# A change to a kernel

A Trainium2 kernel in raw Bass. Each change is traced through the code before it is run; then its result is given, and at the end why.

## The inputs

From the reference program:

~~~python
kernel_name = 'mk_sandwich_d2_jaxref_r4_773f9b'
~~~

The reference program's inputs, by name, type and shape:

~~~text
L0_attn_hidden_states: float32 [4, 512, 512]
L0_attn_in_proj_w: float32 [1024, 512]
L0_attn_gate_proj_w: float32 [1024, 512]
L0_attn_out_proj_w: float32 [512, 1024]
L0_attn_conv_weight: float32 [1024, 4]
L0_attn_conv_bias: float32 [1024]
L0_attn_dt_w: float32 [16, 64]
L0_attn_dt_b: float32 [16]
L0_attn_A_log: float32 [16, 64]
L0_attn_B: float32 [16, 64]
L0_attn_C: float32 [16, 64]
L0_attn_D: float32 [16, 64]
L0_ffn_gate_weight: float32 [8, 512]
L0_ffn_gate_up_weights: float32 [8, 704, 512]
L0_ffn_down_weights: float32 [8, 512, 352]
L0_ffn_shared_gate_up: float32 [1408, 512]
L0_ffn_shared_down: float32 [512, 704]
L1_attn_Wq: float32 [512, 2048]
L1_attn_Wk: float32 [512, 2048]
L1_attn_Wv: float32 [512, 2048]
L1_attn_Wa: float32 [512, 16]
L1_attn_ba: float32 [16]
L1_attn_Wb: float32 [512, 16]
L1_attn_bb: float32 [16]
L1_attn_Wg: float32 [512, 2048]
L1_attn_Wo: float32 [2048, 512]
L1_attn_qcw: float32 [2048, 4]
L1_attn_qcb: float32 [2048]
L1_attn_kcw: float32 [2048, 4]
L1_attn_kcb: float32 [2048]
L1_attn_vcw: float32 [2048, 4]
L1_attn_vcb: float32 [2048]
L1_attn_ln_w: float32 [128]
L1_attn_ln_b: float32 [128]
L1_ffn_switch_w: float32 [8, 262144]
L1_ffn_switch_b: float32 [8]
L1_ffn_w1: float32 [8, 32, 32]
L1_ffn_b1: float32 [8, 32]
L1_ffn_w2: float32 [8, 32, 32]
L1_ffn_b2: float32 [8, 32]
L1_ffn_w3: float32 [512, 512]
L1_ffn_b3: float32 [512]
~~~

## The kernel

This version passes the check below. Parts that the changes do not touch are left out, as marked.

~~~python
from contextlib import ExitStack
import concourse.bass as bass
from concourse import mybir
from concourse.alu_op_type import AluOpType as ALU
ACT = mybir.ActivationFunctionType
AX = mybir.AxisListType
F32 = mybir.dt.float32
U32 = mybir.dt.uint32
I32 = mybir.dt.int32
P = 128
DM = 512
KD = DM // P
NB = 4
SEQ = 512
TPB = SEQ // P
NT = NB * TPB
# ... lines 17 to 26 left out
NH = 16
DH = 128
HG = 4
NG = NH // HG
# ... lines 31 to 37 left out
class Program:
    def __init__(self, nc, io):
        self.nc, self.io = nc, io
# ... lines 41 to 43 left out
    def sem(self, name):
        self.phase_sems.append(self.nc.alloc_semaphore(name=name))
        return self.phase_sems[-1]
# ... lines 47 to 56 left out
    def sb(self, stack, name, shape, dt=F32):
        return stack.enter_context(self.nc.sbuf_tensor(name, shape, dt))
    def ps(self, stack, name, shape, dt=F32):
        return stack.enter_context(self.nc.psum_tensor(name, shape, dt))
# ... lines 61 to 66 left out
    c["ident"] = pr.sb(stack, "ident", [P, P])
# ... lines 68 to 86 left out
def phase_ssm(pr, con, XT, s_gu0):
    nc, io = pr.nc, pr.io
# ... lines 89 to 92 left out
    with ExitStack() as st:
        sb = lambda n, s: pr.sb(st, "a_" + n, s)
        ps = lambda n, s: pr.ps(st, "a_ps_" + n, s)
        sem = lambda n: pr.sem("a_" + n)
# ... lines 97 to 114 left out
        x, yn = sb("x", [P, TPB, DM]), sb("yn", [P, TPB, DM])
        st_, mv = sb("st", [P, TPB, 6]), sb("mv", [P, TPB, 2])
# ... lines 117 to 121 left out
        turned = ps("tp", [P, KD, P])
# ... lines 123 to 134 left out
        decay_done = sem("decay_done")
# ... lines 136 to 512 left out
def top2(e, score, shape, t, route, start):
# ... lines 514 to 516 left out
    def after():
# ... lines 518 to 562 left out
        sb = lambda n, s, dt: pr.sb(stack, "route_" + n, s, dt)
# ... lines 564 to 567 left out
def phase_moe_shared(pr, con, XT, w_gu, gu_loaded, rt, s_gu0):
    nc, io = pr.nc, pr.io
    NF = NSH * len(FT)
    with ExitStack() as st:
        sb = lambda n, s, dt=F32: pr.sb(st, "b_" + n, s, dt)
        ps = lambda n, s: pr.ps(st, "b_ps_" + n, s)
        sem = lambda n: pr.sem("b_" + n)
# ... lines 575 to 597 left out
        logits, earlier, in_tile = as_tiles(y_ps[0]), as_tiles(y_ps[1]), as_tiles(y_ps[2])
        s_gu_loaded, s_dn_loaded = sem("s_gu_loaded"), sem("s_dn_loaded")
        rows_copied = sem("rows_copied")
# ... lines 601 to 676 left out
                for dst, mask in ((earlier, "before"), (in_tile, "ones")):
# ... lines 678 to 724 left out
        def _(e):
# ... lines 726 to 734 left out
            def copies(b):
                for c in range(TPB):
                    e.wait_ge(y_ready, TPB * b + c + TPB + 1)
                    e.wait_ge(y_stored[c % 2], 16 * (TPB // 2 * b + c // 2) + 16)
                    e.activation(y[c % 2][:, :], y_ps[c][:, :], ACT.Copy).then_inc(y_copied, 1)
# ... lines 740 to 743 left out
            e.activation(t["score"][:, :, :], t["score"][:, :, :], ACT.Exp).then_inc(route, 1)
# ... lines 745 to 751 left out
        def _(e):
# ... lines 753 to 769 left out
            def of_choice(dst, table, m):
                for k, one in enumerate(("one1", "one2")):
                    e.wait_ge(route, m)
                    e.tensor_tensor(t["rest"][:, :, :], t[one][:, :, :], table, ALU.mult).then_inc(route, 1)
                    e.wait_ge(route, m + 1)
                    e.tensor_reduce(dst[:, k, :], t["rest"][:, :, :], AX.X, ALU.add).then_inc(route, 1)
# ... lines 776 to 782 left out
            flat = lambda a: a[:, :, :].rearrange("p x n -> p (x n)")
            e.tensor_tensor_scan(flat(count_upto), flat(first_of_expert), flat(count), 0.0, ALU.mult, ALU.add).then_inc(route, 1)
            e.wait_ge(route, m + 2)
            e.tensor_tensor(count[:, :, :], count_upto[:, :, :], count[:, :, :], ALU.subtract).then_inc(route, 1)
# ... lines 787 to 792 left out
            e.tensor_tensor_scan(ends[:, :], con["ones"][:, 0:NE], tiles[:, :], 0.0, ALU.mult, ALU.add).then_inc(route, 1)
            e.wait_ge(route, m + 7)
            e.tensor_tensor(base[:, :], ends[:, :], tiles[:, :], ALU.subtract).then_inc(route, 1)
# ... lines 796 to 814 left out
            e.tensor_tensor_scan(tile_no[:, :], con["ones"][:, 0:NS], con["ones"][:, 0:NS], 0.0, ALU.mult, ALU.add).then_inc(route, 1)
            e.wait_ge(route, m + 6)
            e.tensor_tensor(passed[:, :, :], ends[:, 0:NE - 1].unsqueeze(1).to_broadcast([P, NS, NE - 1]),
                            tile_no[:, :].unsqueeze(2).to_broadcast([P, NS, NE - 1]), ALU.is_lt).then_inc(route, 1)
# ... lines 819 to 824 left out
def phase_moe_experts(pr, con, w_gu, gu_loaded, rt):
    nc, io = pr.nc, pr.io
    NF = len(FT)
    with ExitStack() as st:
        sb = lambda n, s, dt=F32: pr.sb(st, "x_" + n, s, dt)
        ps = lambda n, s: pr.ps(st, "x_ps_" + n, s)
        sem = lambda n: pr.sem("x_" + n)
# ... lines 832 to 873 left out
        def _(e):
            for s, k in ((xt_ready, 2), (act_done, 2), (y_copied, 2), (y_stored[0], 16), (y_stored[1], 16)):
                e.sem_inc(s, k)
            def gather(t, par, half):
                e.wait_ge(xt_ready, t + 1)
                stand(e, pr.waits_passed)
                e.tensor_copy(one_token[par][:, :], rt.token[:, bass.ds(t, 1)]).then_inc(copied, 1)
                e.wait_ge(copied, t + 1)
                stand(e, pr.waits_passed)
                e.indirect_dma_start(x[par][:, :], None, io["xn"].rearrange("b s d -> (b s) d"),
                                     bass.IndirectOffsetOnAxis(one_token[par][:, :], 0)).then_inc(x_loaded[par], 16)
# ... lines 885 to 923 left out
        def _(e):
            e.preload_act_table_set("silu_and_others")
            def copy_xT(t, par):
                e.wait_ge(xt_ready, t + 3)
                e.activation(xT[par][:, :, :], xt_ps[:, :, :], ACT.Copy).then_inc(xt_done, 1)
            def copy_y(t, par, half):
                e.wait_ge(y_ready, t + 1)
                e.wait_ge(y_stored[par], 16 * half + 16)
                e.activation(y[par][:, :], y_ps[par][:, :], ACT.Copy).then_inc(y_copied, 1)
# ... lines 933 to 952 left out
class DeltaInput:
    def __init__(self, pr, stack):
        sb = lambda n, s: pr.sb(stack, "c_" + n, s)
        self.w = {m: sb("w_" + m, [P, KD, HG * DH]) for m in "gkqv"}
        self.conv_t = [sb(f"conv_t{i}", [P, 3, HG, TAPS + 1]) for i in range(2)]
        self.heads = {m: sb(f"{m}T0", [P, HG, SEQ]) for m in "kq"}
# ... lines 959 to 964 left out
    def slot_out(n):
        return "kqv"[n % 3] if n < 11 else "kq"[(n + 1) % 2]
# ... lines 967 to 970 left out
def phase_moe_out(pr, con, XT, rt, tab, first):
    nc, io = pr.nc, pr.io
# ... lines 973 to 975 left out
    with ExitStack() as st:
        sb = lambda n, s, dt=F32: pr.sb(st, "o_" + n, s, dt)
        sem = lambda n: pr.sem("o_" + n)
        x = [sb(f"x{i}", [P, TPB, DM]) for i in range(2)]
        y, yn, xn = sb("y", [P, TPB, DM]), sb("yn", [P, TPB, DM]), sb("xn", [P, TPB, DM])
# ... lines 981 to 985 left out
        y_rs, x_rs = sb("y_rs", [P, TPB]), sb("x_rs", [P, TPB])
# ... lines 987 to 997 stand in the diff
        taps_loaded, ab_loaded = sem("taps_loaded"), sem("ab_loaded")
# ... lines 999 to 1003 left out
        turn_ready, xt_done = sem("turn_ready"), sem("xt_done")
# ... lines 1005 to 1010 stand in the diff
        @block.sync
        def _(e):
# ... lines 1013 to 1017 left out
            e.dma_start(bias[:, :], io["b_ab"].partition_broadcast(P)).then_inc(ab_loaded, 16)
# ... lines 1019 to 1023 left out
            for b in range(NB):
# ... lines 1025 to 1027 left out
                e.dma_start(io["xt_d"][b], XT[:, b, :, :]).then_inc(xt_stored, 16)
                if b + 2 < NB:
# ... lines 1030 to 1037 stand in the diff
                if b >= 2:
                    e.wait_ge(y_done, TPB * (b - 1))
                for c in range(TPB):
                    for k in range(2):
                        n = b * TPB + c
                        e.indirect_dma_start(picked[b % 2][k][:, c, :], None, io["y_slots"].rearrange("t p d -> (t p) d"),
                                             bass.IndirectOffsetOnAxis(rt.slot[:, k, n:n + 1], 0)).then_inc(picked_loaded[b % 2][c], 16)
            pr.clear_retired(e)
        @block.tensor
        def _(e):
            def turn(b):
                for c in range(TPB):
# ... lines 1050 to 1053 left out
                    for k in range(KD):
                        mm = e.transpose(turned[c % 2][:, k, :], xn[:, c, k * P:(k + 1) * P], con["ident"][:, :])
# ... lines 1056 to 1076 left out
            for b in range(NB):
# ... lines 1078 to 1083 left out
                    unit(0)
                if b < NB - 1:
# ... lines 1086 to 1096 stand in the diff
                e.wait_ge(mv_ready, TPB * (b + 1))
                e.activation(ln[:, :], mv[:, :, 1], ACT.Ln, bias=con["eps"][:, :]).then_inc(ln_done, 1)
                e.wait_ge(ln_done, b + 1)
                e.activation(rs[:, :], ln[:, :], ACT.Exp, scale=-0.5).then_inc(rstd, 1)
                e.wait_ge(rstd, b + 1)
                e.wait_ge(offset, b + 1)
                for c in range(TPB):
                    e.activation(dst[:, c, :], src[:, c, :], ACT.Identity, bias=nb[:, c:c + 1], scale=rs[:, c:c + 1]).then_inc(normed, 1)
            def scale_y(b):
                if b > 0:
                    e.wait_ge(x_new, TPB * b)
                scale(b, y, yn, y_means, y_mv, y_ln, y_rs, y_nb, y_ln_done, y_rstd, y_offset, y_normed)
# ... lines 1109 to 1112 left out
            def take_turned(b):
                for c in range(TPB):
                    e.wait_ge(turn_ready, b * TPB + c + 1)
                    e.activation(XT[:, b, :, c * P:(c + 1) * P], turned[c % 2][:, :, :], ACT.Copy).then_inc(xt_done, 1)
# ... lines 1117 to 1148 left out
            e.activation(soft[:, :, :], z[:, :, :], ACT.Abs).then_inc(soft_step, 1)
            e.wait_ge(soft_step, 1)
# ... lines 1151 to 1163 stand in the diff
        @block.vector
        def _(e):
            def means(b, src, ready, stats, st_, mv_ready, mv):
                for c in range(TPB):
                    ready(c)
                    e.bn_stats(st_[:, c, :], src[:, c, :]).then_inc(stats, 1)
# ... lines 1170 to 1187 left out
            def residual(b):
                offset(b, y_mv, y_rs, y_nb, y_rstd, y_offset)
                e.wait_ge(x_loaded[b % 2], 16 * (b // 2 + 1))
                for c in range(TPB):
                    e.wait_ge(y_normed, TPB * b + c + 1)
                    e.tensor_tensor(x[b % 2][:, c, :], x[b % 2][:, c, :], yn[:, c, :], ALU.add).then_inc(x_new, 1)
                means(b, x[b % 2], lambda c: e.wait_ge(x_new, TPB * b + c + 1), x_stats, x_st, x_means, x_mv)
            def taps(u):
                m, h = u // HG, u % HG
                e.wait_ge(tap_done, u + 1)
                for s in range(1, TAPS):
                    if s > 1:
                        e.wait_ge(conv_step, T1 * u + s - 1)
                    o = dest(u)[:, s:SEQ]
# ... lines 1202 to 1207 stand in the diff
            for b in range(1, NB):
                sums(b)
# ... lines 1210 to 1223 left out
            e.wait_ge(ab_loaded, 32)
            e.wait_ge(z_ready, NB)
# ... lines 1226 to 1235 stand in the diff
        w_gu = pr.sb(weights, "b_w_gu", [P, NE, KD, 2 * FE])
        gu_loaded = pr.sem("b_gu_loaded")
        phase_moe_shared(pr, con, XT, w_gu, gu_loaded, rt, s_gu0)
# ... lines 1239 to 1245 stand in the diff
    H4 = [P, HG, P]
    NR = NG * NB
    TAP_STEPS = TAPS - 1
    KEY_SCALE = DH ** -0.5
# ... lines 1250 to 1257 left out
    with ExitStack() as st:
        sb = lambda n, s: pr.sb(st, "c_" + n, s)
        ps = lambda n, s: pr.ps(st, "c_ps_" + n, s)
        sem = lambda n: pr.sem("c_" + n)
# ... lines 1262 to 1265 left out
        heads = [given.heads, {m: sb(f"{m}T1", [P, HG, SEQ]) for m in "kq"}]
# ... lines 1267 to 1275 stand in the diff
        kd = sb("kd", [P, TPB - 1, HG, DH])
        S = sb("S", [P, HG, DH])
# ... lines 1278 to 1290 left out
        pj = [ps(f"pj{i}", [P, SEQ]) for i in range(2)]
        kk_ps, kq_ps, d_ps, z_ps, r_ps, t_ps = (ps(k, [P, SEQ]) for k in ("kk", "kq", "d", "z", "r", "t"))
        by_head = lambda bank: bank[:, :].rearrange("p (h m) -> p h m", h=HG)
        kk, kq, d4, z4, r4, t4 = (by_head(x) for x in (kk_ps, kq_ps, d_ps, z_ps, r_ps, t_ps))
# ... lines 1295 to 1302 left out
        bank_of = [[pj[(s + u + (u > HG + 1)) % 2] for u in range(CONVS)] for s in range(2)]
# ... lines 1304 to 1309 stand in the diff
        ln_loaded = sem("ln_loaded")
# ... lines 1311 to 1324 stand in the diff
        T_turned, R_turned = sem("T_turned"), sem("R_turned")
        T_done, R_done = sem("T_done"), sem("R_done")
        kt_ready, kd_done, vt_ready, v_done = sem("kt_ready"), sem("kd_done"), sem("vt_ready"), sem("v_done")
# ... lines 1328 to 1331 left out
        qS_ready, qS_done = sem("qS_ready"), sem("qS_done")
# ... lines 1333 to 1339 left out
        ot_done = sem("ot_done")
        ot_stored = sem("ot_stored")
        wo_loaded, ahead_loaded = [sem(f"wo_loaded{g}") for g in range(NG)], [sem(f"ahead_loaded{n}") for n in range(AHEAD + 2)]
# ... lines 1343 to 1345 left out
        block = st.enter_context(nc.Block())
        def rounds(e, each, last):
            for r in range(NR - 1):
                each(r, r % 2, (r + 1) // 2)
            last(NR - 1, (NR - 1) % 2)
        after_first = lambda r: r > 0
        @block.sync
        def _(e):
            e.dma_start(ln_w[:, :], io["ln_w"].partition_broadcast(P)).then_inc(ln_loaded, 16)
            e.dma_start(ln_b[:, :], io["ln_b"].partition_broadcast(P)).then_inc(ln_loaded, 16)
# ... lines 1356 to 1359 left out
                e.sem_inc(w_ready[m], NB)
# ... lines 1361 to 1366 stand in the diff
            e.sem_inc(ct_loaded[0], 16)
# ... lines 1368 to 1370 left out
                w_here(m, 0)
# ... lines 1372 to 1377 stand in the diff
                    w_here("k", hg + 1)
                if r + 2 < NR:
# ... lines 1380 to 1382 left out
                if r % NB == NB - 1 and hg + 1 < NG:
# ... lines 1384 to 1396 left out
            e.wait_ge(gp_ready, TPB * (NR - 1))
            load_w_o(0)
            for g in range(1, NG):
                e.wait_ge(pj_ready, CONVS * (NR - 1) + HG * g)
                if g < NG - 1:
                    load_w_o(g)
            e.wait_ge(ot_stored, rounds_before(NR - NB + 1))
            e.wait_ge(Ae_ready, TPB * (NR - 1))
            load_ahead(0)
            load_w_o(NG - 1)
            load_ahead(1)
            e.wait_ge(vt_ready, TPB * NR)
            load_ahead(2)
            e.wait_ge(ot_stored, rounds_before(NR - NB + 2))
# ... lines 1411 to 1416 left out
        def _(e):
# ... lines 1418 to 1438 stand in the diff
                    e.tensor_scalar(gates[buf][:, c], gates[buf][:, c], 0.5, 0.5, ALU.mult, ALU.add).then_inc(g_done, 1)
            def gate_out(q, buf, c):
# ... lines 1441 to 1444 left out
                for i, (b, op) in enumerate(((over_heads(ln_w), ALU.mult), (over_heads(ln_b), ALU.add), (gates[buf][:, c], ALU.mult))):
                    if i > 0:
# ... lines 1447 to 1463 stand in the diff
                made = 0
                e.affine_select(out=upper_of[:, :], in_=con["ones"][:, 0:TPB], compare_op=ALU.is_ge, fill=0.0, base=-BH,
# ... lines 1466 to 1474 left out
                                    pattern=[[1, BB], [-2, BH]], channel_multiplier=0).then_inc(masks_made, 1)
# ... lines 1476 to 1485 stand in the diff
        @block.tensor
        def _(e):
            def unit(q, xb, u, halves_=(0, 1), xs_at=None, gates_before=True):
                for half in halves_:
                    if half == 0:
# ... lines 1491 to 1496 left out
                        elif u == HG + 1:
                            if gates_before:
                                e.wait_ge(A_done, TPB * q)
                        elif u in (HG + 2, HG + 3):
# ... lines 1501 to 1521 left out
            def out_part(n, of):
                for h in of:
                    if h == 0:
                        e.wait_ge(ahead_loaded[n], 16)
                        if n == 0:
                            e.wait_ge(conv_step, TAP_STEPS * (CONVS * (NR - 1) + CONVS + 1))
                        elif n < 3:
                            e.wait_ge(g_copied, TPB * (NR - 1) + HG - 2 + n)
# ... lines 1530 to 1537 left out
            def turn_out(q, c):
                n = q * TPB + c
                e.wait_ge(o_gated, 3 * n + 3)
                e.wait_ge(ot_done, n + 2)
                for h in range(HG):
                    mm = e.transpose(d4[:, h, :], o[:, c, h, :], con["ident"][:, :])
                mm.then_inc(ot_ready, 1)
            def a_round(r, buf, half, last=False):
                qT, kT, vT = (heads[buf][m] for m in "qkv")
                chunk = lambda a, h, c: a[:, h, c * P:(c + 1) * P]
                def next_unit(u, halves_=(0, 1)):
# ... lines 1549 to 1552 left out
                    for half_ in halves_:
                        h = v * HG + half_ * HG // 2
                        out_part(h // NH, range(h % NH, h % NH + HG // 2))
                e.wait_ge(silu_done, CONVS * r + 2 * HG + 4)
                for c in range(TPB):
                    n = r * TPB + c
                    if c > 0:
                        e.wait_ge(A_done, n)
                    elif after_first(r):
                        e.wait_ge(o_done, n)
                    for h in range(HG):
# ... lines 1564 to 1575 stand in the diff
                        gate_piece(r, buf, 0, last)
                    if c < TPB - 1:
                        if c > 0:
                            e.wait_ge(kd_done, r * (TPB - 1) + c)
                        for h in range(HG):
                            mm = e.transpose(r4[:, h, :], chunk(kT, h, c), con["ident"][:, :])
# ... lines 1582 to 1585 left out
                for c in range(TPB):
# ... lines 1587 to 1589 left out
                    for h in range(HG):
                        mm = e.transpose(t4[:, h, :], chunk(vT, h, c), con["ident"][:, :])
                    mm.then_inc(vt_ready, 1)
                    if c < 2:
                        gate_piece(r, buf, 2 + c, last)
                    elif c == 2:
# ... lines 1596 to 1601 stand in the diff
                                mm = e.matmul(z_block[b][down, c, h, :], negL[up, c, h, down], T[up, c, h, up], start=True, stop=True)
                                if c == TPB - 1 and h == HG - 1:
                                    mm.then_inc(zl_ready, 1)
                def r_blocks():
                    e.wait_ge(A_done, r * TPB + TPB)
                    e.wait_ge(kd_done, (r + 1) * (TPB - 1))
                    e.wait_ge(R_done, TPB * r + 2)
                    e.wait_ge(zl_done, 4 * r + 2)
                    for c in range(TPB):
                        for h in range(HG):
                            for b, (up, down) in enumerate(zip(even_of, odd_of)):
# ... lines 1613 to 1615 left out
                def turn_inverse(p):
# ... lines 1617 to 1621 left out
                    for c in (2 * p, 2 * p + 1):
                        for h in range(HG):
                            mm = e.transpose(t_pair[p][:, c % 2, h, :], R[upper_half, c, h, :], con["ident"][upper_half, upper_half])
# ... lines 1625 to 1707 left out
        def _(e):
# ... lines 1709 to 1722 left out
            def store(n, dst):
                e.wait_ge(ot_ready, n + 1)
                e.wait_ge(ot_stored, 16 * n + 16)
                e.activation(oT[:, :, :], d4, ACT.Copy).then_inc(ot_done, 1)
                e.wait_ge(ot_done, n + 3)
                e.dma_start(dst, oT[:, :, :]).then_inc(ot_stored, 16)
# ... lines 1729 to 1735 left out
            def keep(n):
                e.wait_ge(ahead_ready, n + 1)
                e.activation(given.kept_out(n), ahead_bank[n][:, :], ACT.Copy).then_inc(ahead_kept, 1)
            ot_round = io["ot_d"].rearrange("g b c p h m -> (g b) c p h m")
            def a_round(r, buf, half, last=False):
                next_tap = lambda u: None if last else tap(r + 1, 1 - buf, u, 16 * half + 16)
                next_silu = lambda u: None if last else silu(r + 1, 1 - buf, u)
                def store_before(c):
# ... lines 1744 to 1759 stand in the diff
                    for q in range(TPB):
                        on_q = slice(32 * q, 32 * q + 32)
                        e.activation(corners[on_q, c, :, :], negL[on_q, c, :, on_q], ACT.Copy).then_inc(corner_cut, 1)
# ... lines 1763 to 1765 left out
                if after_first(r):
# ... lines 1767 to 1770 left out
                for c in range(TPB - 1):
# ... lines 1772 to 1774 left out
                    e.activation(negv[:, c], t4, ACT.Copy, scale=-1.0).then_inc(v_done, 1)
                    if after_first(r):
# ... lines 1777 to 1779 left out
                e.activation(negv[:, TPB - 1], t4, ACT.Copy, scale=-1.0).then_inc(v_done, 1)
                if after_first(r):
# ... lines 1782 to 1784 left out
                def spread(dst, src, q, done):
                    on_q = slice(32 * q, 32 * q + 32)
                    e.activation(dst[on_q, :, :, on_q].rearrange("p c h m -> p (c h) m"),
                                 src[on_q].rearrange("p c h m -> p (c h) m"), ACT.Copy).then_inc(done, 1)
# ... lines 1789 to 1794 left out
                for b, (up, down) in enumerate(zip(even_of, odd_of)):
                    e.wait_ge(zl_ready, 4 * r + b + 1)
                    e.activation(Z[down, :, :, up], z_block[b][down], ACT.Copy).then_inc(zl_done, 1)
# ... lines 1798 to 1801 left out
                e.activation(R[even_of[1], :, :, odd_of[1]], r_block[1][even_of[1]], ACT.Copy).then_inc(rb_done, 1)
# ... lines 1803 to 1805 left out
                for p in range(PAIRS):
                    e.wait_ge(tl_ready, PAIRS * r + p + 1)
                    e.activation(T[upper_half, 2 * p:2 * p + 2, :, upper_half], t_pair[p][upper_half], ACT.Copy).then_inc(tl_done, 1)
                for p in range(PAIRS):
                    e.wait_ge(zl_ready, 4 * r + 3 + p)
                    e.activation(Z[lower_half, 2 * p:2 * p + 2, :, upper_half], z_pair[p][lower_half], ACT.Copy).then_inc(zl_done, 1)
# ... lines 1812 to 1815 left out
                for c in range(TPB):
                    n = r * TPB + c
                    e.wait_ge(err_ready, n + 1)
                    e.activation(err[:, :, :], z4, ACT.Copy, scale=-1.0).then_inc(err_done, 1)
# ... lines 1820 to 1840 left out
            e.wait_ge(ot_stored, 16 * NR * TPB + 16)
# ... lines 1842 to 1848 stand in the diff
                e.wait_ge(halves_made, 2)
# ... lines 1850 to 1854 left out
            def taps(q, buf, u, ct_at):
# ... lines 1856 to 1859 left out
                for s in range(1, TAPS):
                    if s > 1:
                        e.wait_ge(conv_step, (CONVS * q + u + 2) * TAP_STEPS + s - 1)
                    oc = conv[:, u % 4, s:SEQ]
                    e.scalar_tensor_tensor(oc, bank_of[buf][u][:, 0:SEQ - s], conv_t[buf][:, m, h, TAPS - 1 - s:TAPS - s], oc,
                                           ALU.mult, ALU.add).then_inc(conv_step, 1)
            def diagonal_inverse(r):
# ... lines 1867 to 1870 left out
                e.transpose(block_L[:, :, :], mats(corners[:, :, :, :]).unsqueeze(2).to_broadcast([P, BB, 2, NM])).then_inc(sub_step, 1)
                for i in range(BB - 1):
# ... lines 1873 to 1875 left out
                    e.tensor_tensor(t, block_L[:, i + 1:BB, i].unsqueeze(2).to_broadcast([P, n, k]),
                                    block_X[:, i, 0:k].unsqueeze(1).to_broadcast([P, n, k]), ALU.mult).then_inc(sub_step, 1)
# ... lines 1878 to 1916 left out
            def norm_part(q, c):
                if c == 0:
                    norm_mean(q)
                elif c == 1:
                    norm_guess(q)
                    norm_refine(q, (0,))
                elif c == 2:
                    norm_refine(q, (1, 2))
                    norm_offset(q)
            def a_round(r, buf, half, last=False):
# ... lines 1927 to 1943 stand in the diff
                        next_taps(c)
                if not after_first(r):
# ... lines 1946 to 1956 left out
                for c in range(TPB):
                    n, m = r * TPB + c, r * (TPB - 1) + c
                    oc = o[:, c]
                    if c > 0:
# ... lines 1961 to 1972 stand in the diff
                        if c == 0:
# ... lines 1974 to 1980 stand in the diff
                        if after_first(r):
                            e.wait_ge(ot_ready, (r - 1) * TPB + 1)
                        e.tensor_copy(oc, kk).then_inc(o_done, 1)
                    else:
                        e.wait_ge(qS_done, m)
                        e.tensor_tensor(oc, oc, kk, ALU.add).then_inc(o_done, 1)
# ... lines 1987 to 1990 left out
            def tail(r, buf):
# ... lines 1992 to 1995 left out
                for c in range(TPB):
# ... lines 1997 to 1999 left out
                    for i, (b, op) in enumerate(((over_heads(ln_w), ALU.mult), (over_heads(ln_b), ALU.add), (gates[buf][:, c], ALU.mult))):
# ... lines 2001 to 2004 left out
def phase_out(pr, con, XT, given):
    nc, io = pr.nc, pr.io
# ... lines 2007 to 2009 left out
    with ExitStack() as st:
        sb = lambda n, s: pr.sb(st, "d_" + n, s)
        ps = lambda n, s: pr.ps(st, "d_ps_" + n, s)
        sem = lambda n: pr.sem("d_" + n)
# ... lines 2014 to 2018 left out
        yn, xn = [sb(f"yn{i}", [P, DM]) for i in range(2)], [sb(f"xn{i}", [P, DM]) for i in range(2)]
# ... lines 2020 to 2041 left out
        turned = ps("tp", [P, KD, P])
# ... lines 2043 to 2047 left out
        bank = {n: ring[n - AHEAD] if n < AHEAD + 6 else yo[(n - AHEAD) % 2] for n in range(AHEAD, NT)}
# ... lines 2049 to 2069 left out
        def _(e):
# ... lines 2071 to 2097 left out
            for dst, name in ((w1, "w1"), (w2, "w2"), (b1, "b1"), (b2, "b2")):
                e.dma_start(dst[:], io[name]).then_inc(loaded, 16)
            e.dma_start(switch_b[:, :], io["switch_b"].partition_broadcast(P)).then_inc(loaded, 16)
            e.dma_start(b3[:, :], io["b3"].partition_broadcast(P)).then_inc(loaded, 16)
# ... lines 2102 to 2137 left out
        def _(e):
# ... lines 2139 to 2158 left out
            def route_logits(b):
# ... lines 2160 to 2162 left out
                e.matmul(l_ps[:, :, :], con["ones"][:, :], part[b % 2][:, :, :], start=True, stop=True).then_inc(logits_ready, 1)
# ... lines 2164 to 2230 left out
        def _(e):
            def take_turned(n):
                e.wait_ge(turn_ready, n + 1)
                e.activation(XT[:, n // TPB, :, n % TPB * P:(n % TPB + 1) * P], turned[:, :, :], ACT.Copy).then_inc(xt_done, 1)
            def scale(n, dst, src, means, mv, ln_done, ln, rstd, rs, offset, nb, normed):
# ... lines 2236 to 2238 left out
                e.activation(rs[:, :], ln[:, :], ACT.Exp, scale=-0.5).then_inc(rstd, 1)
                e.wait_ge(rstd, n + 1)
                e.wait_ge(offset, n + 1)
                e.activation(dst, src, ACT.Identity, bias=nb[:, 0:1], scale=rs[:, 0:1]).then_inc(normed, 1)
# ... lines 2243 to 2251 left out
            def exponentials(b):
                e.wait_ge(route, ROUTE_STEPS * b + ROUTE_FRONT)
                e.activation(t["score"][:, :, :], t["score"][:, :, :], ACT.Exp).then_inc(exp_done, 1)
# ... lines 2255 to 2290 left out
        def _(e):
            def statistics(n, src, stats, st_, means, mv):
                e.bn_stats(st_[:, :], src).then_inc(stats, 1)
# ... lines 2294 to 2311 left out
            def chunk(n):
# ... lines 2313 to 2320 left out
                e.tensor_tensor(xc, xc, yn[n % 2][:, :], ALU.add).then_inc(x_new, 1)
# ... lines 2322 to 2348 left out
            def choose(b):
                m = ROUTE_STEPS * b + ROUTE_BACK
                def pick(dst, table, of, step):
                    i = step // 2 % 2
                    e.wait_ge(route, step)
                    e.tensor_tensor(chosen[i][:, :, :], table[:, :, :], of.unsqueeze(1).to_broadcast([P, FH, NE]), ALU.mult).then_inc(route, 1)
                    e.wait_ge(route, step + 1)
                    e.tensor_reduce(dst, chosen[i][:, :, :], AX.X, ALU.add).then_inc(route, 1)
                    return step + 2
                def pick_bias(dst, table, of, step):
                    e.wait_ge(route, step)
                    e.tensor_tensor(chosen[0][:, 0, :], table[:, :], of, ALU.mult).then_inc(route, 1)
                    e.wait_ge(route, step + 1)
                    e.tensor_reduce(dst, chosen[0][:, 0, :], AX.X, ALU.add).then_inc(route, 1)
                    return step + 2
                def by_block(dst, first, second, step):
                    e.wait_ge(route, step)
                    e.tensor_scalar(dst, t[first][:, 0, :], odd_block[:, 0:1], None, ALU.mult).then_inc(route, 1)
                    e.wait_ge(route, step + 1)
                    e.scalar_tensor_tensor(dst, t[second][:, 0, :], odd_block[:, 1:2], dst, ALU.mult, ALU.add).then_inc(route, 1)
# ... lines 2369 to 2446 left out
def program(nc, io):
    for name in ("x1", "x2", "x3", "xn", "y_shared"):
        io[name] = nc.dram_tensor(name, [NB, SEQ, DM], F32).ap()
# ... lines 2450 to 2455 stand in the diff
        con = constants(pr, lasting)
        XT = pr.sb(lasting, "XT", [P, NB, KD, SEQ])
        with ExitStack() as first:
# ... lines 2459 to 2466 left out
            with ExitStack() as tables:
                tab = gate_tables(pr, tables)
                phase_moe_out(pr, con, XT, rt, tab, given)
                pr.retire_sems()
                phase_delta(pr, con, XT, tab, given)
# ... lines 2472 to 2520 left out
    arrays, io = {}, {}
# ... lines 2522 to 2524 left out
        io[name] = nc.dram_tensor(f"in_{name}", a.shape, mybir.dt.from_np(a.dtype), kind="ExternalInput").ap()
# ... lines 2526 to 2529 left out
~~~

## The check

Each version is built for the chip and then run in the instruction-level simulator with its race detector on. The run must end, and the outputs must be finite and agree with the reference within bounds. A version can fail by a data race, a semaphore race, a deadlock, NaN or inf, wrong values, a read of memory that it has not written, or a refusal by the build. The simulator fills memory that was never written with NaN and refuses most reads of bytes that still belong to an earlier tile. The race detector takes semaphore waits and drains, with what follows from them, as order. Queue order serves between TensorE's matmuls and transposes, except in the row-tile case below; on another engine it does not order a compute instruction's write after an earlier compute instruction's read, whatever the distance. It also counts as data races, when nothing orders them, two engines on one PSUM bank and 32-partition quadrant, reads included; two matmuls from different row tiles of one tiling mode into one bank and quadrant; and two Pool instructions in which different Q7 cores both read or both write the same 16 partitions, the cores being counted from each operand's start partition. A wait on an engine's compute instruction covers its earlier compute instructions. Most reads of SBUF or PSUM bytes last written under another tensor's name are refused, padding included.

## Change 1, to the kernel above

~~~diff
--- before.py
+++ after.py
@@ -987,11 +987,13 @@
         y_nb, x_nb = sb("y_nb", [P, TPB]), sb("x_nb", [P, TPB])
         w_ab, bias = sb("w_ab", [P, KD, 2 * NH]), sb("bias", [P, 2 * NH])
         z, soft = sb("z", [P, NT, 2 * NH]), sb("soft", [P, NT, 2 * NH])
-        log_beta = sb("log_beta", [P, NG, NB, TPB, HG])
+        log_decay, log_beta = sb("log_decay", [P, NG, NB, TPB, HG]), sb("log_beta", [P, NG, NB, TPB, HG])
+        from_middle = sb("from_middle", [P, P])
+        cum, cum_rows = (yn[:, i, 0:2 * P].rearrange("p (k m) -> p k m", m=P) for i in range(2))
         turned = [pr.ps(st, f"o_ps_tp{i}", [P, KD, P]) for i in range(2)]
         z_ps = pr.ps(st, "o_ps_z", [P, NT, 2 * NH])
-        cum_pair, cum_all = pr.ps(st, "o_ps_cum0", [P, 2, NT * NH]), pr.ps(st, "o_ps_cum1", [P, NT * NH])
-        cum_ps = [cum_pair[:, 0, :], cum_pair[:, 1, :], cum_all[:, :]]
+        cum_pairs = [pr.ps(st, f"o_ps_cum{i}", [P, 2, NT * NH]) for i in range(2)]
+        cum_ps = [cum_pairs[i][:, k, :] for i in range(2) for k in range(2)]
         pj = [pr.ps(st, f"o_ps_pj{i}", [P, SEQ]) for i in range(PJ)]
         shared_loaded, x_loaded = [sem(f"shared_loaded{i}") for i in range(2)], [sem(f"x_loaded{i}") for i in range(2)]
         w_loaded = {m: sem(f"w_{m}_loaded") for m in "kqv"}
@@ -1005,6 +1007,7 @@
         x_stored, xt_stored = sem("x_stored"), sem("xt_stored")
         z_ready, z_done, soft_step = sem("z_ready"), sem("z_done"), sem("soft_step")
         logs_done, cum_ready, tables_done = sem("logs_done"), sem("cum_ready"), sem("tables_done")
+        middle_made, cum_copied, rows_ready, rows_copied, rows_stored = sem("middle_made"), sem("cum_copied"), sem("rows_ready"), sem("rows_copied"), sem("rows_stored")
         pj_ready, tap_done, conv_step, silu_done = sem("pj_ready"), sem("tap_done"), sem("conv_step"), sem("silu_done")
         block = st.enter_context(nc.Block())
         dest = lambda u: first.heads["kqv"[u // HG]][:, u % HG, :]
@@ -1030,8 +1033,11 @@
                     e.wait_ge(y_done, TPB * (b + 1))
                     e.wait_ge(x_stored, 16 * (b + 1))
                     load(b + 2)
+            e.wait_ge(rows_copied, 1)
+            e.dma_start(io["cum_d"].rearrange("(i p) m -> p i m", p=P), cum_rows[:, :, :]).then_inc(rows_stored, 16)
             e.wait_ge(x_stored, 16 * NB)
             e.wait_ge(xt_stored, 16 * NB)
+            e.wait_ge(rows_stored, 16)
         @block.gpsimd
         def _(e):
             for b in range(NB):
@@ -1086,11 +1092,16 @@
                     unit(3 * b + 1)
                     unit(3 * b + 2)
                 gate_logits(b)
+            e.wait_ge(middle_made, 1)
+            e.wait_ge(logs_done, NG)
+            for dst, mask in zip(cum_ps, (from_middle, con["before"], con["upto"], con["ones"])):
+                e.matmul(dst, mask[:, :], log_decay[:, :, :, :, :].rearrange("p g b c h -> p (g b c h)"),
+                         start=True, stop=True).then_inc(cum_ready, 1)
             unit(UNITS - 1)
-            e.wait_ge(logs_done, NG)
-            for dst, mask in zip(cum_ps, ("before", "upto", "ones")):
-                e.matmul(dst, con[mask][:, :], tab["log_decay"][:, :, :, :, :].rearrange("p g b c h -> p (g b c h)"),
-                         start=True, stop=True).then_inc(cum_ready, 1)
+            e.wait_ge(cum_copied, 1)
+            for i in range(2):
+                mm = e.transpose(turned[0][:, i, :], cum[:, i, :], con["ident"][:, :])
+            mm.then_inc(rows_ready, 1)
         @block.scalar
         def _(e):
             def scale(b, src, dst, mv_ready, mv, ln, rs, nb, ln_done, rstd, offset, normed):
@@ -1151,13 +1162,15 @@
             e.activation(soft[:, :, :], soft[:, :, :], ACT.Exp, scale=-1.0).then_inc(soft_step, 1)
             e.wait_ge(soft_step, 2)
             e.activation(soft[:, :, :], soft[:, :, :], ACT.Ln, bias=1.0).then_inc(soft_step, 1)
+            flat = lambda a: a[:, :, :, :, :].rearrange("p g b c h -> p (g b c h)")
+            e.wait_ge(cum_ready, 2)
+            e.activation(cum.rearrange("p i m -> p (i m)"), cum_ps[0], ACT.Copy).then_inc(cum_copied, 1)
+            for i, name in enumerate(("decay_before", "decay_upto", "decay_all")):
+                e.wait_ge(cum_ready, 2 if i == 0 else 4)
+                e.activation(flat(tab[name]), cum_ps[i + 1], ACT.Exp).then_inc(tables_done, 1)
+            e.wait_ge(rows_ready, 1)
+            e.activation(cum_rows[:, :, :], turned[0][:, 0:2, :], ACT.Copy).then_inc(rows_copied, 1)
             tap(UNITS - 1)
-            flat = lambda a: a[:, :, :, :, :].rearrange("p g b c h -> p (g b c h)")
-            e.wait_ge(logs_done, 2 * NG)
-            e.activation(flat(tab["beta"]), flat(log_beta), ACT.Exp).then_inc(tables_done, 1)
-            for i, name in enumerate(("decay_before", "decay_upto", "decay_all")):
-                e.wait_ge(cum_ready, max(i + 1, 2))
-                e.activation(flat(tab[name]), cum_ps[i], ACT.Exp).then_inc(tables_done, 1)
             e.preload_act_table_set("silu_and_others")
             for u in range(2 * HG - 1, UNITS):
                 silu(u)
@@ -1202,6 +1215,7 @@
                     e.scalar_tensor_tensor(o, pj[u % PJ][:, 0:SEQ - s], first.conv_t[0][:, m, h, TAPS - 1 - s:TAPS - s], o,
                                            ALU.mult, ALU.add).then_inc(conv_step, 1)
             x_shift = lambda b: offset(b, x_mv, x_rs, x_nb, x_rstd, x_offset)
+            e.tensor_scalar(from_middle[:, :], con["upto"][:, :], con["upto"][:, P // 2 - 1:P // 2], None, ALU.subtract).then_inc(middle_made, 1)
             sums(0)
             residual(0)
             x_shift(0)
@@ -1226,10 +1240,14 @@
             e.tensor_tensor(z[:, :, :], z_ps[:, :, :], bias[:, :].unsqueeze(1).to_broadcast([P, NT, 2 * NH]), ALU.add).then_inc(z_done, 1)
             e.wait_ge(z_done, 1)
             e.wait_ge(soft_step, 3)
-            for i, table in enumerate((tab["log_decay"], log_beta)):
+            for i, table in enumerate((log_decay, log_beta)):
                 for g in range(NG):
                     e.scalar_tensor_tensor(as_rows(table, g), of_group(z, g, NH * i), 0.0, of_group(soft, g, NH * i),
                                            ALU.min, ALU.subtract).then_inc(logs_done, 1)
+            e.wait_ge(logs_done, 2 * NG)
+            e.wait_ge(cum_copied, 1)
+            flat = lambda a: a[:, :, :, :, :].rearrange("p g b c h -> p (g b c h)")
+            e.tensor_tensor(flat(tab["gain"]), flat(log_beta), cum.rearrange("p i m -> p (i m)"), ALU.subtract).then_inc(tables_done, 1)
             taps(UNITS - 1)
 def phase_moe(pr, con, XT, rt, s_gu0):
     with ExitStack() as weights:
@@ -1239,7 +1257,7 @@
         phase_moe_experts(pr, con, w_gu, gu_loaded, rt)
 def gate_tables(pr, stack):
     return {k: pr.sb(stack, k + "_all", [P, NG, NB, TPB, HG]) for k in
-            ("beta", "log_decay", "decay_before", "decay_upto", "decay_all")}
+            ("gain", "decay_before", "decay_upto", "decay_all")}
 def phase_delta(pr, con, XT, tab, given):
     nc, io = pr.nc, pr.io
     HC = HG * DH
@@ -1267,9 +1285,9 @@
         heads[1]["v"] = given.heads["v"]
         gates = [sb(f"gate{i}", [P, TPB, HG, DH]) for i in range(2)]
         conv = given.conv
-        beta, log_decay, before, upto, whole = (sb(k, [P, TPB, HG]) for k in ("beta", "log_decay", "before", "upto", "whole"))
-        masked_la, masked_b = sb("masked_la", [P, HG, P]), sb("masked_b", [P, HG, P])
-        G = sb("G", [P, 2, HG, P])
+        gain, before, upto, whole = ([tab[k][:, r // NB, r % NB] for r in range(NR)] for k in ("gain", "decay_before", "decay_upto", "decay_all"))
+        not_yet = sb("not_yet", [P, P])
+        G = sb("G", [P, TPB, HG, P])
         negL = sb("negL", [P, TPB, HG, P])
         A, Z, negv, o = in_XT
         R, T = sb("R", [P, TPB, HG, P]), sb("T", [P, TPB, HG, P])
@@ -1304,6 +1322,7 @@
         for s in range(2):
             bank_of[s][HG + 1] = kq_ps
         on_heads = lambda a, c: a[:, c, :].unsqueeze(2).to_broadcast(H4)
+        of_round = io["cum_d"].rearrange("(r q) m -> r (q m)", r=NR)
         over_heads = lambda m: m[:, :].unsqueeze(1).to_broadcast(H4)
         w_loaded = {m: sem(f"w_{m}_loaded") for m in "kgqv"}
         w_ready = {m: sem(f"w_{m}_ready") for m in "kgqv"}
@@ -1311,14 +1330,13 @@
         xs_loaded = [sem(f"xs_loaded{i}") for i in range(2)]
         ct_loaded = [sem(f"ct_loaded{i}") for i in range(2)]
         masks_made, cleared, halves_made = sem("masks_made"), sem("cleared"), sem("halves_made")
-        tables = sem("tables")
+        before_scaled = sem("before_scaled")
         pj_ready, gp_ready = sem("pj_ready"), sem("gp_ready")
         tap_done = sem("tap_done")
         conv_step = sem("conv_step")
         silu_done = sem("silu_done")
         g_copied, g_done = sem("g_copied"), sem("g_done")
-        la_masked, b_masked = sem("la_masked"), sem("b_masked")
-        d_ready, decay_done, G_done = sem("d_ready"), sem("decay_done"), sem("G_done")
+        cum_loaded, cum_masked, G_biased, G_done = sem("cum_loaded"), sem("cum_masked"), sem("G_biased"), sem("G_done")
         kk_ready, L_done, A_done = sem("kk_ready"), sem("L_done"), sem("A_done")
         corner_cut = sem("corner_cut")
         sub_step = sem("sub_step")
@@ -1361,6 +1379,9 @@
             def load_round(q):
                 e.dma_start(xs[q % 2][:, :, :], io["xt_d"][q % NB]).then_inc(xs_loaded[q % 2], 16)
                 e.dma_start(conv_t[q % 2][:, :, :, :], io["conv_t"][q // NB]).then_inc(ct_loaded[q % 2], 16)
+            def load_cum(r):
+                e.dma_start(G[:, :, :, :].rearrange("p c h m -> p (c h m)"), of_round[r].partition_broadcast(P)).then_inc(cum_loaded, 16)
+            load_cum(0)
             load_round(1)
             load_w("g", 0)
             e.dma_start(xs[0][:, :, :], io["xt_d"][0]).then_inc(xs_loaded[0], 16)
@@ -1372,6 +1393,10 @@
             for r in range(NR):
                 hg = r // NB
                 before_next = r % NB == NB - 2 and hg + 1 < NG
+                if r + 1 < NR:
+                    e.wait_ge(A_done, TPB * (r + 1))
+                    e.wait_ge(kd_done, (TPB - 1) * (r + 1))
+                    load_cum(r + 1)
                 if before_next:
                     e.wait_ge(pj_ready, CONVS * (r + 1) + HG)
                     load_w("k", hg + 1)
@@ -1418,21 +1443,13 @@
             for s, k in ((conv_step, (CONVS + 2) * TAP_STEPS), (silu_done, CONVS + 4), (ot_done, 2), (ot_stored, 16),
                          (pj_ready, CONVS), (tap_done, CONVS)):
                 e.sem_inc(s, k)
-            def copy_tables(r):
-                for dst, name in ((beta, "beta"), (log_decay, "log_decay"), (before, "decay_before"),
-                                  (upto, "decay_upto"), (whole, "decay_all")):
-                    src = tab[name][:, :, :, :, :].rearrange("p g b c h -> p (g b) c h")
-                    e.tensor_copy(dst[:, :, :].unsqueeze(1), src[:, bass.ds(r, 1)]).then_inc(tables, 1)
-                e.wait_ge(tables, 6 * r + 5)
-                e.tensor_scalar(before[:, :, :], before[:, :, :], KEY_SCALE, None, ALU.mult).then_inc(tables, 1)
-                e.wait_ge(tables, 6 * r + 6)
-            def mask_gates(r, c):
-                if c > 0:
-                    e.wait_ge(d_ready, r * TPB + c)
-                e.tensor_tensor(masked_la[:, :, :], on_heads(log_decay, c), over_heads(con["upto"]), ALU.mult).then_inc(la_masked, 1)
-                if c > 0:
-                    e.wait_ge(G_done, r * TPB + c)
-                e.tensor_tensor(masked_b[:, :, :], on_heads(beta, c), over_heads(con["upto"]), ALU.mult).then_inc(b_masked, 1)
+            def bias_gains(r):
+                e.wait_ge(cum_loaded, 16 * (r + 1))
+                for c in range(TPB):
+                    e.tensor_tensor(G[:, c], G[:, c], over_heads(not_yet), ALU.add).then_inc(cum_masked, 1)
+                for c in range(TPB):
+                    e.wait_ge(cum_masked, TPB * r + c + 1)
+                    e.tensor_tensor(G[:, c], G[:, c], on_heads(gain[r], c), ALU.add).then_inc(G_biased, 1)
             def finish_gates(r, buf):
                 for c in range(TPB):
                     e.wait_ge(g_copied, r * TPB + c + 1)
@@ -1447,17 +1464,13 @@
                         e.wait_ge(o_gated, 3 * n + i)
                     e.tensor_tensor(o[:, c], o[:, c], b, op).then_inc(o_gated, 1)
             def a_round(r, buf, last=False):
-                for c in range(1, TPB):
-                    mask_gates(r, c)
                 finish_gates(r, buf)
                 if after_first(r):
                     e.wait_ge(T_turned, r + 1)
                     for c in range(TPB):
                         gate_out(r - 1, 1 - buf, c)
                 if not last:
-                    e.wait_ge(qS_done, (r + 1) * (TPB - 1))
-                    copy_tables(r + 1)
-                    mask_gates(r + 1, 0)
+                    bias_gains(r + 1)
             def tail(r, buf):
                 a_round(r, buf, last=True)
             def set_up():
@@ -1476,10 +1489,13 @@
                 made += 3
                 e.wait_ge(masks_made, made)
                 e.memset(R[:, :, :, :], 0.0).then_inc(cleared, 1)
-                e.wait_ge(cleared, 2)
+                e.wait_ge(cleared, 3)
             e.memset(negL[:, :, :, 0:1], 0.0).then_inc(cleared, 1)
-            copy_tables(0)
-            mask_gates(0, 0)
+            e.tensor_scalar(not_yet[:, :], con["upto"][:, :], -1.0, 1e30, ALU.add, ALU.mult).then_inc(cleared, 1)
+            all_before = tab["decay_before"][:, :, :, :, :].rearrange("p g b c h -> p (g b c h)")
+            e.tensor_scalar(all_before, all_before, KEY_SCALE, None, ALU.mult).then_inc(before_scaled, 1)
+            e.wait_ge(cleared, 2)
+            bias_gains(0)
             set_up()
             rounds(e, lambda r, buf, half: a_round(r, buf), tail)
             pr.clear_retired(e)
@@ -1564,12 +1580,6 @@
                         e.matmul(kk[:, h, :], chunk(kT, h, c), chunk(kT, h, c), start=True, stop=True)
                         mm = e.matmul(kq[:, h, :], chunk(kT, h, c), chunk(qT, h, c), start=True, stop=True)
                     mm.then_inc(kk_ready, 1)
-                    e.wait_ge(la_masked, n + 1)
-                    if c > 0:
-                        e.wait_ge(decay_done, n)
-                    elif after_first(r):
-                        e.wait_ge(ot_done, (r - 1) * TPB + 2)
-                    e.matmul(d4, con["after"][:, :], masked_la[:, :, :], start=True, stop=True).then_inc(d_ready, 1)
                     if c == TPB - 1:
                         if last:
                             out_part(0, range(NH - HG, NH))
@@ -1596,6 +1606,8 @@
                         next_unit(HG - 1)
                 def z_blocks():
                     e.wait_ge(T_done, 2 * (r + 1))
+                    if after_first(r):
+                        e.wait_ge(ot_done, (r - 1) * TPB + 2)
                     for c in range(TPB):
                         for h in range(HG):
                             for b, (up, down) in enumerate(zip(even_of, odd_of)):
@@ -1744,16 +1756,14 @@
                     if after_first(r):
                         store((r - 1) * TPB + c, ot_round[r - 1, c])
                 e.preload_act_table_set("exp_and_others")
+                def gains(c):
+                    e.wait_ge(G_biased, r * TPB + c + 1)
+                    e.activation(G[:, c], G[:, c], ACT.Exp).then_inc(G_done, 1)
+                gains(0)
                 for c in range(TPB):
                     n = r * TPB + c
-                    e.wait_ge(d_ready, n + 1)
-                    if c >= 2:
-                        e.wait_ge(A_done, n - 1)
-                        e.wait_ge(kd_done, r * (TPB - 1) + c - 1)
-                    elif after_first(r):
-                        e.wait_ge(A_done, n - 1)
-                        e.wait_ge(kd_done, r * (TPB - 1))
-                    e.activation(G[:, c % 2], d4, ACT.Exp).then_inc(decay_done, 1)
+                    if c < TPB - 1:
+                        gains(c + 1)
                     e.wait_ge(L_done, n + 1)
                     if not after_first(n):
                         e.wait_ge(cleared, 1)
@@ -1842,7 +1852,8 @@
         @block.vector
         def _(e):
             def set_up():
-                e.wait_ge(cleared, 2)
+                e.wait_ge(cleared, 3)
+                e.wait_ge(before_scaled, 1)
                 e.tensor_reduce(upper[:, :], upper_of[:, :], AX.X, ALU.add).then_inc(halves_made, 1)
                 e.wait_ge(halves_made, 1)
                 e.tensor_scalar(lower[:, :], upper[:, :], -1.0, 1.0, ALU.mult, ALU.add).then_inc(halves_made, 1)
@@ -1927,17 +1938,14 @@
                 next_taps = lambda u: None if last else taps(r + 1, 1 - buf, u, 16 * half + 16)
                 for c in range(TPB):
                     n = r * TPB + c
-                    e.wait_ge(decay_done, n + 1)
-                    e.wait_ge(b_masked, n + 1)
-                    e.tensor_tensor(G[:, c % 2], G[:, c % 2], masked_b[:, :, :], ALU.mult).then_inc(G_done, 1)
                     e.wait_ge(G_done, n + 1)
                     e.wait_ge(kk_ready, n + 1)
-                    e.scalar_tensor_tensor(negL[:, c, :, 1:P], kk[:, :, 1:P], -KEY_SCALE * KEY_SCALE, G[:, c % 2, :, 0:P - 1],
+                    e.scalar_tensor_tensor(negL[:, c, :, 1:P], kk[:, :, 1:P], -KEY_SCALE * KEY_SCALE, G[:, c, :, 0:P - 1],
                                            ALU.mult, ALU.mult).then_inc(L_done, 1)
-                    e.scalar_tensor_tensor(A[:, c], kq, KEY_SCALE, G[:, c % 2], ALU.mult, ALU.mult).then_inc(A_done, 1)
+                    e.scalar_tensor_tensor(A[:, c], kq, KEY_SCALE, G[:, c], ALU.mult, ALU.mult).then_inc(A_done, 1)
                     if c < TPB - 1:
                         e.wait_ge(kt_ready, r * (TPB - 1) + c + 1)
-                        e.scalar_tensor_tensor(kd[:, c], r4, KEY_SCALE, G[:, c % 2, :, P - 1:P].to_broadcast(H4), ALU.mult, ALU.mult).then_inc(kd_done, 1)
+                        e.scalar_tensor_tensor(kd[:, c], r4, KEY_SCALE, G[:, c, :, P - 1:P].to_broadcast(H4), ALU.mult, ALU.mult).then_inc(kd_done, 1)
                     if after_first(r):
                         norm_part(r - 1, c)
                     if c < TPB - 1:
@@ -1961,12 +1969,12 @@
                         e.wait_ge(kS_ready, m)
                         e.wait_ge(v_done, n + 1)
                         for h in range(HG):
-                            e.scalar_tensor_tensor(negv[:, c, h, :], r4[:, h, :], before[:, c, h:h + 1], negv[:, c, h, :],
+                            e.scalar_tensor_tensor(negv[:, c, h, :], r4[:, h, :], before[r][:, c, h:h + 1], negv[:, c, h, :],
                                                    ALU.mult, ALU.add).then_inc(v_less, 1)
                         if after_first(r):
                             e.wait_ge(ot_ready, (r - 1) * TPB + c + 1)
                         e.wait_ge(qS_ready, m)
-                        e.tensor_tensor(oc, t4, on_heads(upto, c), ALU.mult).then_inc(qS_done, 1)
+                        e.tensor_tensor(oc, t4, on_heads(upto[r], c), ALU.mult).then_inc(qS_done, 1)
                         norm_stats(r, c - 1)
                     if c < TPB - 1:
                         e.wait_ge(dS_ready, m + 1)
@@ -1974,7 +1982,7 @@
                             e.tensor_copy(S[:, :, :], kq).then_inc(S_done, HG)
                         else:
                             for h in range(HG):
-                                e.scalar_tensor_tensor(S[:, h, :], S[:, h, :], whole[:, c, h:h + 1], kq[:, h, :],
+                                e.scalar_tensor_tensor(S[:, h, :], S[:, h, :], whole[r][:, c, h:h + 1], kq[:, h, :],
                                                        ALU.mult, ALU.add).then_inc(S_done, 1)
                     e.wait_ge(Ae_ready, n + 1)
                     if c == 0:
@@ -2450,6 +2458,7 @@
     io["xt_d"] = nc.dram_tensor("xt_d", [NB, P, KD, SEQ], F32).ap()
     io["slot_token"] = nc.dram_tensor("slot_token", [NS * P, 1], U32).ap()
     io["y_slots"] = nc.dram_tensor("y_slots", [NS, P, DM], F32).ap()
+    io["cum_d"] = nc.dram_tensor("cum_d", [2 * P, P], F32).ap()
     io["ot_d"] = nc.dram_tensor("ot_d", [NG, NB, TPB, P, HG, P], F32).ap()
     pr = Program(nc, io)
     with pr.lasting as lasting:
~~~

### Trace

1. Hunks in order.
 - moe_out: `log_decay` becomes local; `from_middle` is new; `cum`, `cum_rows` are views of `yn`; `cum_pairs` is two PSUM banks.
 - Five semaphores are added.
 - Sync: stores `cum_rows` to `cum_d`.
 - PE: four mask matmuls before `unit(UNITS - 1)`, two transposes after.
 - Scalar: copies `cum`, three Exps, copies rows; `tap(UNITS - 1)` comes later.
 - Vector: makes `from_middle` and `gain`.
 - `gate_tables`: four tables.
 - phase_delta: `G` has four chunks; `not_yet`, `of_round`, `load_cum`, `bias_gains`, `gains` are new; mask products, the d matmul and their waits go; the `ot_done` wait moves to `z_blocks`; `cleared` counts to 3; `before_scaled` is new.
 - `cum_d` is a [256, 128] DRAM tensor.

2. PSUM of moe_out. `[P, 2, NT * NH]` is 2 x 256 fp32 = 2 KiB, one bank, twice. The old pair was one bank and `cum_all` held 1 KiB of another, so the bank count stays. Each of the four matmuls writes 256 columns with `start=True`. The second in a bank clears bits over the whole bank but not data, as the Trainium skill's PSUM page states, and nothing accumulates there.

3. Do ACT and PE meet on a cum bank? ACT reads bank 0 after `wait_ge(cum_ready, 2)`, when both writes there are over; `cum_ps[2]` and `cum_ps[3]` are read after 4. PE's third and fourth writes go to bank 1. Closed by these counts.

4. Is `yn` free when ACT writes `cum`? Its last reader is `residual(NB - 1)` on Vector, which precedes the `logs_done` instructions there. PE waits `logs_done` NG, and ACT waits `cum_ready`. The chain covers the read. The bytes keep the name `yn`. The sync store reads them after `rows_copied` and ends under `wait_ge(rows_stored, 16)`.

5. Is `turned[0]` free for the transposes? ACT's last `take_turned` precedes its `cum_copied` activation, and PE waits `cum_copied` 1. ACT reads after `rows_ready`, which sits on the second transpose. No conflict.

6. Can moe_out hang? PE waits `middle_made` (Vector's first instruction) and `logs_done` 4. Vector reaches the logs before `taps(UNITS - 1)`; it needs z from `gate_logits`, issued earlier on PE, and `soft_step` 3. ACT then waits `cum_ready` 2, 4 and `rows_ready`; PE gets there through `unit(UNITS - 1)`, whose pj bank was used by an earlier unit. Taps of earlier units precede the logs on Vector. Then ACT's `tap` runs and Vector's taps follow `gain`, which needs `cum_copied` only. The inner waits of `unit` are left out, but no printed edge points back.

7. Values. With upto[k, m] = 1 for k <= m, `from_middle` gives cum_m minus the sum up to row 63. `gain` = log_beta - cum. `G` starts as cum_i of every key partition, gets 0 or -1e30, then gain_j: cum_i - cum_j + log_beta_j for j <= i. The old form was exp(sum over j < k <= i) times beta, the same. The offset at row 63 cancels. The masked exponent is about -1e30, so Exp gives 0, finite. Centring keeps the cancellation error small.

8. Layout. Transposing `cum[:, i, :]` puts flat column i*128+p at row p; the store uses "(i p) m -> p i m", so `cum_d` row = flat (g b c h). `of_round` takes 16 rows per r, that is (c h), 16 x 128 = 2048 elements, matching `G[:, :, :, :]` per partition. r = g*NB + b also matches `tab[k][:, r // NB, r % NB]`. Indices agree.

9. Is `G` overwritten early by `load_cum(r + 1)`? Readers in round r: ACT Exp in place, then Vector's negL, A, kd. Sync waits `A_done` 4(r+1) and `kd_done` 3(r+1). For r=0: 4 and 3; r=7: 32 and 24; r=14 loads the last, r=15 none. Both waits cover all Vector reads, and through `G_done` the ACT and Pool accesses. `cum_loaded` gains 16 per round, only one load in flight.

10. Does sync's earlier wait starve weights? At r=3 the g load comes after `A_done` 16. PE needs w_k before that, loaded at r=2 with `w_here("k", hg + 1)`. `next_unit(HG - 1)` stands in the vt loop after the kk loop, so the q and v units come later still; `unit` at u == HG + 1 itself waits `A_done`. Round gates for r=4 use w_g loaded in iteration 3. No cycle.

11. Pool, round 0: negL memset (`cleared` 1), `not_yet` (2), table scaling, wait 2, `bias_gains(0)` waits 16, then `set_up` with R's memset (3). The second add to each chunk waits `cum_masked` TPB*r + c + 1, so same-engine order is by semaphore. All operands are in SBUF at partition 0. Vector waits `cleared` 3 and `before_scaled` 1 before writing R or reading `before`. ACT's `cleared` 1 still means negL, the first increment.

12. Removed waits on PE: `la_masked`, `decay_done`, `ot_done`. `la_masked` covered Pool's clears of negL and R. PE reads negL after `T_done` and R after inverse steps that come from Vector and ACT, behind their `cleared` waits. r4 at c=0 of a round rests on `o_done` n, after `v_less` on Vector. The d bank now meets PE in `z_blocks`: it waits `ot_done` (r-1)*4+2; for r=2 that is 6, four stores plus the initial 2, so round 0's last read of `d4` is over. Bank assignments of z_block and gate pieces are left out; nothing printed puts d earlier.

13. Removed on ACT: `d_ready`, `A_done`, `kd_done`. PE reads of T, R, Z in round r-1 are covered by `L_done`, behind `kk_ready`. `gains(c + 1)` touches only its own chunk of `G`, ordered by `G_biased`. Removed on Vector: `decay_done`, `b_masked`; `G_done` n+1 implies `G_biased`, hence Pool's gate_out(r-2), and ACT's earlier reads of negL. Gates buffers written by ACT are protected the same way.

14. Pool dropped `qS_done`, which guarded the copied tables; these are now read-only lists, so nothing is overwritten. gate_out keeps `T_turned`, which follows Vector's norm parts. `bias_gains(r + 1)` waits for round r only, so no cycle arises.

15. Space. phase_delta: G +4 KiB, not_yet +0.5, masked pair -4, copies -0.3, tables -1. moe_out: +1.5 -1 KiB. Growth is small and the total cannot be formed.

16. Forecast: a pass is expected. The riskiest access is the DMA into `G`, closed by `wait_ge(A_done, TPB * (r + 1))` with `kd_done`; next is the d bank after the moved `ot_done` wait, whose bank map is unseen.

Verdict before the run: it passes the check (chance of passing: 77 in 100).

### Result

The version passed the check. It also gave the right result on a Trainium2 chip.

## Why change 1 passed

A near version failed with a data race:

~~~text
PsumBankConflict: PSUM bank conflict (core 0): DVE READ(o_ps_cum0) and the earlier PE WRITE(o_ps_cum0) both use PSUM bank 3, partitions 0-31, and nothing orders them: the earlier instruction is PE instruction #1744 and engine DVE is only synchronized with PE instructions through #1743.
Prior Instruction I-5094 :  PE Matmult out=[dt.float32@o_ps_cum0_set+256:[[512, 128], [1, 256]]] in=[dt.float32@o_log_decay_set:[[256, 128], [1, 256]], dt.float32@before_set:[[128, 128], [1, 128]]] start_tensor_calc=True stop_tensor_calc=True tile_size=(128, 128) tile_position=(0, 0)  update:S[o_cum_ready]++1
[cut]
~~~

From that version to this one:

~~~diff
--- before.py
+++ after.py
@@ -1164,8 +1164,8 @@
             e.activation(soft[:, :, :], soft[:, :, :], ACT.Ln, bias=1.0).then_inc(soft_step, 1)
             flat = lambda a: a[:, :, :, :, :].rearrange("p g b c h -> p (g b c h)")
-            e.wait_ge(cum_ready, 1)
-            e.activation(cum[:, :, :].rearrange("p i m -> p (i m)"), cum_ps[0], ACT.Copy).then_inc(cum_copied, 1)
+            e.wait_ge(cum_ready, 2)
+            e.activation(cum.rearrange("p i m -> p (i m)"), cum_ps[0], ACT.Copy).then_inc(cum_copied, 1)
             for i, name in enumerate(("decay_before", "decay_upto", "decay_all")):
-                e.wait_ge(cum_ready, i + 2)
+                e.wait_ge(cum_ready, 2 if i == 0 else 4)
                 e.activation(flat(tab[name]), cum_ps[i + 1], ACT.Exp).then_inc(tables_done, 1)
             e.wait_ge(rows_ready, 1)
@@ -1246,7 +1246,7 @@
                                            ALU.min, ALU.subtract).then_inc(logs_done, 1)
             e.wait_ge(logs_done, 2 * NG)
-            e.wait_ge(cum_ready, 1)
+            e.wait_ge(cum_copied, 1)
             flat = lambda a: a[:, :, :, :, :].rearrange("p g b c h -> p (g b c h)")
-            e.tensor_tensor(flat(tab["gain"]), flat(log_beta), cum_ps[0], ALU.subtract).then_inc(tables_done, 1)
+            e.tensor_tensor(flat(tab["gain"]), flat(log_beta), cum.rearrange("p i m -> p (i m)"), ALU.subtract).then_inc(tables_done, 1)
             taps(UNITS - 1)
 def phase_moe(pr, con, XT, rt, s_gu0):
~~~

The place most easily broken is the shared PSUM bank in `phase_moe_out`. `cum_pairs` puts `cum_ps[0]` and `cum_ps[1]` in one bank: 2 x 256 fp32 fill 2 KiB. The Trainium skill says that PSUM must be guarded by bank and quadrant, not by address, and the stated check counts reads as well.

In the near version Vector read `cum_ps[0]` after `e.wait_ge(cum_ready, 1)`, when only the first matmul was known to be over. The second, with mask `before`, writes `o_ps_cum0` at column 256. The message names exactly that pair: the DVE read and PE instruction #1744, with DVE synchronized only through #1743.

Here ACT waits `cum_ready` 2 before `cum_ps[0]`, so both writes to that bank are over. Vector waits `cum_copied` and takes `gain` from `cum`, which lies in SBUF, so it no longer touches the bank. That also removes a likely read-read conflict of Vector with ACT's Exp of `cum_ps[1]` (not run). The second bank is read only after `cum_ready` 4, by ACT alone.

The ACT copy after `cum_ready` 1 had the same weakness in the near version; the message names only the DVE read. The version here also gave the right result on a chip.

The trace in hindsight. The forecast was right. Step 3 decided it: ACT's counts 2 and 4 match the two matmuls in each bank. It asked only about ACT and PE; Vector's part is closed in passing by step 6, where `gain` "needs `cum_copied` only". Step 16 ranked the DMA into `G` above this bank, although the near version failed at the bank. Steps 5 and 6 leaned partly on left-out lines for `turned` and `unit`, and step 12 on the unprinted bank assignments of the z blocks and gate pieces. The pass settles the d bank's order for the checker, along with the space that step 15 could not total.

To carry over. When matmul outputs are packed two to a PSUM bank, check that each reader on another engine is ordered with every write to that bank and quadrant, not only to the columns it reads, and that no two engines read one quadrant of the bank unordered.
